# A change to a kernel

A Trainium2 kernel in raw Bass. Each change is traced through the code before it is run; then its result is given, and at the end why.

## The inputs

From the reference program:

~~~python
kernel_name = 'mk_perceiver_d2_seqx_r4_3369b1'
~~~

The reference program's inputs, by name, type and shape:

~~~text
x: float32 [2, 256, 256]
ctx_768: float32 [2, 4096, 192]
L0_xattn_Wq: float32 [256, 1024]
L0_xattn_Wk: float32 [192, 1024]
L0_xattn_Wv: float32 [192, 1024]
L0_xattn_Wo: float32 [1024, 256]
L0_xattn_bo: float32 [256]
L0_xattn_q_down: float32 [256, 32]
L0_xattn_q_up: float32 [32, 1024]
L0_xattn_q_alpha: float32 [1]
L0_xattn_k_down: float32 [192, 32]
L0_xattn_k_up: float32 [32, 1024]
L0_xattn_k_alpha: float32 [1]
L0_xattn_v_down: float32 [192, 32]
L0_xattn_v_up: float32 [32, 1024]
L0_xattn_v_alpha: float32 [1]
L0_xattn_o_down: float32 [1024, 32]
L0_xattn_o_up: float32 [32, 256]
L0_xattn_o_alpha: float32 [1]
L0_xattn_Wk_ipa: float32 [192, 1024]
L0_xattn_Wv_ipa: float32 [192, 1024]
L0_attn_W_in: float32 [1288, 256]
L0_attn_b_in: float32 [1288]
L0_attn_conv_w: float32 [768, 4]
L0_attn_conv_b: float32 [768]
L0_attn_dt_bias: float32 [8]
L0_attn_A_log: float32 [8]
L0_attn_D: float32 [8]
L0_attn_norm_w: float32 [512]
L0_attn_W_out: float32 [256, 512]
L0_attn_b_out: float32 [256]
L0_ffn_gate_w: float32 [8, 256]
L0_ffn_w_gate: float32 [8, 128, 256]
L0_ffn_w_up: float32 [8, 128, 256]
L0_ffn_w_down: float32 [8, 256, 128]
L1_xattn_Wq: float32 [256, 256]
L1_xattn_bq: float32 [256]
L1_xattn_Wk: float32 [192, 256]
L1_xattn_bk: float32 [256]
L1_xattn_Wv: float32 [192, 256]
L1_xattn_bv: float32 [256]
L1_xattn_Wo: float32 [256, 256]
L1_xattn_bo: float32 [256]
L1_xattn_ln_gamma: float32 [256]
L1_xattn_ln_beta: float32 [256]
L1_attn_w_q: float32 [256, 256]
L1_attn_w_k: float32 [256, 256]
L1_attn_w_v: float32 [256, 256]
L1_attn_w_o: float32 [256, 256]
L1_ffn_gate_w: float32 [8, 256]
L1_ffn_beta: float32 [8]
L1_ffn_gate_proj_w: float32 [8, 256, 512]
L1_ffn_up_proj_w: float32 [8, 256, 512]
L1_ffn_down_proj_w: float32 [8, 512, 256]
L1_ffn_shared_gate_w: float32 [1, 256, 512]
L1_ffn_shared_up_w: float32 [1, 256, 512]
L1_ffn_shared_down_w: float32 [1, 512, 256]
~~~

## The kernel

This version passes the check below. Parts that the changes do not touch are left out, as marked.

~~~python
from contextlib import ExitStack
import numpy as np
import concourse.bass as bass
from concourse import mybir
from concourse.alu_op_type import AluOpType as ALU
F32 = mybir.dt.float32
F32R = mybir.dt.float32r
U32 = mybir.dt.uint32
ACT = mybir.ActivationFunctionType
AX = mybir.AxisListType.X
P = 128
B = 2
L = 256
D = 256
T = B * L
TT = T // P
# ... lines 17 to 23 left out
class Core:
    def __init__(self, nc, ctx, args):
# ... lines 26 to 28 left out
        self.ident = self.sbuf(ctx, "ident", [P, P])
        self.ones = self.sbuf(ctx, "ones", [P, P])
        self.psum = ctx.enter_context(nc.psum_tensor("psum_banks", [P, 8, BANK], F32))
    def sbuf(self, ctx, name, shape, dtype=F32, side=None):
        return ctx.enter_context(self.nc.sbuf_tensor(self.unused(name), shape, dtype, side=side or "left"))
    def sem(self, ctx, name, lasting=False):
        semaphore = (self.program if lasting else ctx).enter_context(self.nc.semaphore(self.unused(name)))
        if not lasting:
            assert semaphore.num not in self.counted, "a semaphore that hasn't been cleared since its last use"
            self.counted.add(semaphore.num)
        return semaphore
    def clear_semaphores(self):
# ... lines 41 to 43 left out
        with self.nc.Block() as block:
            @block.gpsimd
            def _(pool):
                for first, last in zip(firsts, lasts):
# ... lines 48 to 54 left out
def setup(core, meanwhile):
    nc = core.nc
    with ExitStack() as ctx:
        x_in = core.sem(ctx, "x_in")
        zeroed = core.sem(ctx, "zeroed")
        with nc.Block() as block:
# ... lines 61 to 67 left out
            def _(pool):
                pool.memset(core.ident[:, :], 0.0).then_inc(zeroed, 1)
                pool.memset(core.ones[:, :], 1.0)
                pool.wait_ge(zeroed, 1)
                pool.affine_select(out=core.ident[:, :], in_=core.ident[:, :], compare_op=ALU.not_equal, fill=1.0,
                                   base=0, pattern=[[-1, P]], channel_multiplier=1)
def layernorm_transposed(core, xnT, tag, meanwhile=None):
    nc, psum = core.nc, core.psum
    with ExitStack() as ctx:
# ... lines 77 to 88 left out
        with nc.Block() as block:
# ... lines 90 to 116 left out
            def _(pe):
                for t in range(TT):
                    pe.wait_ge(xn_ready, t + 1)
                    for c in range(DC):
                        last = pe.transpose(psum[:, c, t * P:(t + 1) * P], xn[:, t, c * P:(c + 1) * P],
                                            core.ident[:, :])
# ... lines 123 to 159 left out
def l0_weights(core, w_parts, s, wk, wv, parts_stored):
    nc, psum = core.nc, core.psum
    wq, raw, up, down, alpha = s.wq, s.raw, s.up, s.down, s.alpha
    with ExitStack() as ctx:
# ... lines 164 to 173 left out
        with nc.Block() as block:
# ... lines 175 to 180 left out
            def _(pe):
                for semaphore, count in s.loads:
                    pe.wait_ge(semaphore, count)
                for i in range(6):
                    last = pe.transpose(psum[0:RANK, i // 4, i % 4 * P:(i % 4 + 1) * P], down[:, i, :], core.ident[:, :])
# ... lines 186 to 224 left out
def l0_queries(core, wq, xnT, qT, last, tokens):
    nc, psum = core.nc, core.psum
    with ExitStack() as ctx:
        q_done = core.sem(ctx, "q_done")
        q_kept = core.sem(ctx, "q_kept")
        with nc.Block() as block:
            @block.sync
            def _(sp):
                for dst, src in last.pairs:
                    sp.dma_start(dst, src).then_inc(last.arrived, 16)
                for step in range(tokens.SLOTS):
                    tokens.start(sp, step)
# ... lines 237 to 272 left out
def l0_last_weights_and_context(core, last, qT, p_ipaT, parts_stored, first_w, tokens, started, cA_hi, cA_lo, cB):
    nc, psum = core.nc, core.psum
    HK = H0 * IPA
    G, SLOTS, STEPS_C = tokens.G, tokens.SLOTS, tokens.STEPS
    tok, wA, wB = last.tok, last.wA, last.wB
    with ExitStack() as ctx:
# ... lines 279 to 284 left out
        top = core.sbuf(ctx, "s_ipa_max", [P, TT * H0])
# ... lines 286 to 303 left out
        with nc.Block() as block:
            @block.sync
            def _(sp):
# ... lines 307 to 310 left out
                for i in range(started, STEPS_C):
                    if i >= SLOTS:
                        sp.wait_ge(turned, i - SLOTS + 1)
                    tokens.start(sp, i)
# ... lines 315 to 318 left out
            def _(pe):
                def turn(i):
                    pe.wait_ge(tokens.arrived[i % SLOTS], 32 * (i // SLOTS + 1))
# ... lines 322 to 324 left out
                    turn_tokens(pe, core, 2 * (i % 2), tokens.tok[:, i % SLOTS, :, :]).then_inc(turned, 1)
                pe.wait_ge(last.arrived, 16 * len(last.pairs))
                pe.transpose(psum[:, 4, 0:B * IPA], tok[:, 0:P], core.ident[0:B * IPA, 0:B * IPA])
                pe.transpose(psum[0:CB, 4, B * IPA:2 * B * IPA], tok[:, P:CD],
                             core.ident[0:B * IPA, 0:B * IPA]).then_inc(tok_turned, 1)
                turn(0)
# ... lines 331 to 337 left out
                turn(1)
                pe.wait_ge(k_ready, 4)
                for b in range(B):
# ... lines 341 to 344 left out
                    turn(2 + b)
                for t in range(TT):
                    pe.wait_ge(sT_kept, t // 2 + 1)
                    done = pe.transpose(psum[:, 4, t * HK:(t + 1) * HK], sT[:, t * P:(t + 1) * P], core.ident[0:HK, 0:HK])
                done.then_inc(s_done, 1)
                for i in range(4, STEPS_C - 1):
                    turn(i)
                pe.wait_ge(soft, 5)
                for t in range(TT):
                    done = pe.transpose(psum[0:HK, 5, t * P:(t + 1) * P],
                                        e[:, t * H0:(t + 1) * H0, :].rearrange("p h k -> p (h k)"), core.ident[:, :])
                done.then_inc(p_turned, 1)
                turn(STEPS_C - 1)
            @block.vector
            def _(dve):
# ... lines 360 to 389 left out
                dve.tensor_reduce(top[:, :], sp, AX, ALU.max).then_inc(soft, 1)
                dve.wait_ge(soft, 1)
                dve.tensor_tensor(s[:, :, :], sp, top[:, :, None].to_broadcast([P, TT * H0, IPA]),
# ... lines 393 to 444 left out
def turn_tokens(pe, core, bank, tok):
    for g in range(4):
        for w in range(2):
            last = pe.transpose(core.psum[:, bank + w, g * P:(g + 1) * P], tok[:, g, w * P:(w + 1) * P], core.ident[:, :])
# ... lines 449 to 454 left out
        self.core, self.b = core, b
# ... lines 456 to 458 left out
        rows = slice(step * self.G * P, (step + 1) * self.G * P)
# ... lines 460 to 462 left out
FIRST_STEP = -1
LAST_STEP = UNITS * STEPS
# ... lines 465 to 478 left out
def steps_of_pieces():
    first, second, top, behind = ({g: [] for g in range(FIRST_STEP, LAST_STEP)} for _ in range(4))
    for m in range(1, UNITS):
        for c in range(CHUNKS):
            if (m, c) != (1, 0):
                second[key_step(m, c)].append(("keys", m, c))
            for i in range(2):
                top[max_step(m, c, i)].append(("max", m, c, i))
# ... lines 487 to 493 left out
    return first, second, top, behind
# ... lines 495 to 500 left out
def l0_attention(core, keep, late, first_w, cA_hi, cA_lo, cB, qT, p_ipaT):
# ... lines 502 to 507 left out
    first, second, top, behind = steps_of_pieces()
    in_bank0 = [("keys", 1, 0)] + [p for g in range(FIRST_STEP, LAST_STEP) for p in first[g] + second[g] + behind[g]]
    before_in_bank0 = dict(zip(in_bank0, [("keys", 0, CHUNKS - 2)] + in_bank0))
    wide = nc.dram_tensor("ctx_second_wide", (N, 2 * P), F32, kind="Internal").ap()
    with ExitStack() as ctx:
# ... lines 513 to 518 left out
        neg_max = core.sbuf(ctx, "neg_max", [P, 4])
# ... lines 520 to 525 left out
        sem = lambda n: core.sem(ctx, n)
# ... lines 527 to 570 left out
        with nc.Block() as block:
# ... lines 572 to 669 left out
            def _(dve):
# ... lines 671 to 705 left out
                def maxima(m):
                    dve.wait_ge(m_read, (m + 1) * CHUNKS * 2)
                    dve.tensor_reduce(neg_max[:, :], part_max[:, :, :, :].rearrange("p h t c -> p (h t) c"), AX,
# ... lines 709 to 768 left out
                for g in range(FIRST_STEP, LAST_STEP):
# ... lines 770 to 774 left out
                    for piece in top[g][:1] + second[g] + top[g][1:] if maximum_first(g) else second[g] + top[g]:
# ... lines 776 to 797 left out
            def _(pe):
# ... lines 799 to 806 left out
                def prepare(piece, alone=False):
# ... lines 808 to 849 left out
                    if kind in ("turn_a", "turn_b"):
                        c, part = piece[2], cA_lo if kind == "turn_a" else cB
                        pe.wait_ge(tok_in[c % 4], (c // 4 + 1) * 32)
                        for g in range(CHUNK // P):
                            tile = slice(c * CHUNK + g * P, c * CHUNK + (g + 1) * P)
                            last = pe.transpose(psum[:, bank, g * P:(g + 1) * P], part[:, tile].bitcast(F32), core.ident[:, :])
                        last.then_inc(turned, 1)
                def spread_maxima(m):
                    pe.wait_ge(max_ready, m + 1)
                    for i in range(2):
                        for h in range(2):
                            at = 2 * h + i
                            last = pe.matmul(psum[rows(h), 1, i * P:(i + 1) * P], neg_max[:, at:at + 1].to_broadcast([P, HD0]),
                                             core.ident[:, :], start=True, stop=True, tile_position=(0, HD0 * h))
# ... lines 864 to 918 left out
                def output_part(step):
                    ident = core.ident
                    if 1 <= step <= 8:
                        pe.wait_ge(o_kept, step)
                    if step in (0, 1):
                        if step == 0:
                            pe.wait_ge(wo_in, 16 * len(o.wo_pairs))
                        for i in range(4):
                            last = pe.transpose(psum[0:RANK, 0, i * P:(i + 1) * P], o.down[:, 4 * step + i, :], ident[:, :])
# ... lines 928 to 933 left out
                    if step == 6:
                        pe.wait_ge(ipa_in, 16 * len(o.ipa_pairs))
                        pe.transpose(psum[:, 0, 0:B * IPA], o.tok[:, 0:P], ident[0:B * IPA, 0:B * IPA])
                        pe.transpose(psum[0:CB, 0, B * IPA:2 * B * IPA], o.tok[:, P:CD],
                                     ident[0:B * IPA, 0:B * IPA]).then_inc(o_turned, 1)
# ... lines 939 to 972 left out
                for g in range(FIRST_STEP, LAST_STEP):
# ... lines 974 to 988 left out
                    for piece in top[g][:1]:
# ... lines 990 to 992 left out
                    for piece in top[g][1:]:
# ... lines 994 to 1002 left out
def l0_cross_attention(core, keep):
# ... lines 1004 to 1006 left out
    with ExitStack() as attention, ExitStack() as late:
# ... lines 1008 to 1011 left out
        with ExitStack() as early:
# ... lines 1013 to 1017 left out
            tokens = ContextLoads(core, early, 0)
# ... lines 1019 to 1022 left out
            l0_queries(core, w_qkv.wq, xnT, qT, last, tokens)
            l0_last_weights_and_context(core, last, qT, p_ipaT, parts_stored, first_w, tokens, tokens.SLOTS, cA_hi, cA_lo, cB)
# ... lines 1025 to 1034 left out
def turned_weights(core, items, tag, loads):
    nc, psum = core.nc, core.psum
    with ExitStack() as ctx:
        turned = core.sem(ctx, tag + "_w_turned")
        kept = [core.sem(ctx, f"{tag}_w_kept{i}") for i in range(2)]
        with nc.Block() as block:
            @block.tensor
            def _(pe):
                for semaphore, count in loads:
                    pe.wait_ge(semaphore, count)
                for i, (src, dst) in enumerate(items):
# ... lines 1046 to 1048 left out
                    pe.transpose(psum[0:cols, i % 8, 0:rows], src, core.ident[0:rows, 0:rows]).then_inc(turned, 1)
            @block.scalar
            def _(act):
                for i, (src, dst) in enumerate(items):
# ... lines 1053 to 1057 left out
            def _(dve):
                for i, (src, dst) in enumerate(items):
# ... lines 1060 to 1063 left out
def start_loads(core, ctx, pairs, tag):
# ... lines 1065 to 1078 left out
    return [(semaphore, 16 * len(lot)) for semaphore, lot in zip(arrived, lots)]
# ... lines 1080 to 1173 left out
def ssm_scan(core, s):
    nc, psum = core.nc, core.psum
    UNITS = B * SH
    with ExitStack() as ctx:
# ... lines 1178 to 1197 left out
        with nc.Block() as block:
# ... lines 1199 to 1213 left out
            def _(pe):
# ... lines 1215 to 1220 left out
                for t in range(TT):
                    if t >= 2:
                        pe.wait_ge(x_ready, t - 1)
                    for c in range(XT):
                        last = pe.transpose(psum[:, 2 + t % 2, c * P:(c + 1) * P], s.xbc[:, c, t * P:(t + 1) * P],
                                            core.ident[:, :])
# ... lines 1227 to 1387 left out
def l0_state_space(core, s):
    with ExitStack() as ctx:
# ... lines 1390 to 1398 left out
        items = [(s.w_in[:, t, c * P:(c + 1) * P], s.w_inT[:, c, t * P:(t + 1) * P])
                 for t in range(full) for c in range(DC)]
        items += [(s.w_in[0:SH, full, c * P:(c + 1) * P], s.w_inT[:, c, full * P:DPROJ]) for c in range(DC)]
        items += [(s.w_out[:, r, c * P:(c + 1) * P], s.w_outT[:, c, r * P:(r + 1) * P])
                  for r in range(DC) for c in range(XT)]
        turned_weights(core, items, "ssm", s.loads)
# ... lines 1405 to 1409 left out
def route(core, xnT, gate_w, beta, top, weight, tag):
    nc, psum = core.nc, core.psum
    with ExitStack() as ctx:
# ... lines 1413 to 1420 left out
        index_f = core.sbuf(ctx, tag + "_index_f", [P, TT, top])
        e = core.sbuf(ctx, tag + "_exp_logit", [P, TT, EX])
        sigmoid = core.sbuf(ctx, tag + "_sigmoid", [P, TT, EX])
        chosen = core.sbuf(ctx, tag + "_chosen", [P, top, TT, EX])
# ... lines 1425 to 1436 left out
        with nc.Block() as block:
# ... lines 1438 to 1447 left out
            def _(pe):
                pe.wait_ge(gate_in, loads)
                for c in range(DC):
                    last = pe.transpose(psum[:, 0, c * EX:(c + 1) * EX], gate[:, c * P:(c + 1) * P],
                                        core.ident[0:EX, 0:EX])
# ... lines 1453 to 1464 left out
            def _(dve):
# ... lines 1466 to 1488 left out
                dve.tensor_copy(index_f[:, :, :], index[:, :, 0:top]).then_inc(index_ready, 1)
# ... lines 1490 to 1494 left out
                for k in range(top):
                    for t in range(TT):
                        out = weight[:, t, :] if top == 1 else chosen[:, k, t, :]
                        dve.scalar_tensor_tensor(out, number[:, :], index_f[:, t, k:k + 1], sigmoid[:, t, :],
                                                 ALU.is_equal, ALU.mult).then_inc(picked, 1)
                if top == 2:
                    dve.wait_ge(picked, top * TT)
# ... lines 1502 to 1512 left out
def l0_mixture(core, s):
    nc, psum, a = core.nc, core.psum, core.args
    with ExitStack() as ctx:
# ... lines 1516 to 1519 left out
        items = []
        for e in range(EX):
            items += [(s.raw[:, k, e, c * P:(c + 1) * P], gate_upT[:, e, k, c, :]) for k in range(2) for c in range(DC)]
            items += [(s.raw_down[:, e, c, :], downT[:, e, c * P:(c + 1) * P]) for c in range(DC)]
        turned_weights(core, items, "moe0", s.loads)
        layernorm_transposed(core, xnT, "moe0")
        route(core, xnT, a["L0_ffn_gate_w"], None, 1, weight, "moe0")
        with ExitStack() as late:
# ... lines 1528 to 1540 left out
            with nc.Block() as block:
                @block.tensor
                def _(pe):
                    for t in range(TT):
                        last = pe.transpose(psum[0:EX, 0, t * P:(t + 1) * P], weight[:, t, :], core.ident[:, :])
                    last.then_inc(turned, 1)
                    pe.wait_ge(weightT_ready, 1)
                    def spread_weight(e):
                        if e >= 1:
                            pe.wait_ge(xs_ready, e)
                        pe.matmul(psum[:, 1, :], core.ident[0:EX, e:e + 1].to_broadcast([EX, P]), weightT[:, :],
# ... lines 1552 to 1614 left out
def fetch_expert(s, engine, slot, sources, at):
    for dst, src, k in zip((s.w_gu[:, slot, 0], s.w_gu[:, slot, 1], s.wd[:, slot]), sources, (DC, DC, MT)):
# ... lines 1617 to 1777 left out
H1, HD1 = 16, 16
GROUP = 4
GROUPS = H1 // GROUP
GD = GROUP * HD1
VW = HD1 + 1
HEAD_PAIRS = H1 // 2
SCALE1 = HD1 ** -0.5
NORM_EPS = 1e-12
def l1x_queries(core, s):
    nc, psum = core.nc, core.psum
    with ExitStack() as ctx:
# ... lines 1789 to 1795 left out
        q_hi = core.sbuf(ctx, "q1_normed_hi", [P, TT, H1, HD1], F32R)
        qn = core.sbuf(ctx, "q1_parts", [P, TT, H1, 4, HD1])
# ... lines 1798 to 1806 left out
        with nc.Block() as block:
            @block.tensor
            def _(pe):
# ... lines 1810 to 1814 left out
                for t in range(TT):
                    pe.wait_ge(qn_ready, 2 * t + 2)
                    for pair in range(HEAD_PAIRS):
                        last = pe.transpose(psum[:, pair, t * P:(t + 1) * P],
                                            qn[:, t, 2 * pair:2 * pair + 2, :, :].rearrange("p h a d -> p (h a d)"),
                                            core.ident[:, :])
# ... lines 1821 to 1825 left out
            def _(dve):
# ... lines 1827 to 1836 left out
                for t in range(TT):
                    dve.tensor_scalar(q_hi[:, t, :, :], s.Qp[:, t, :].rearrange("p (h d) -> p h d", d=HD1),
                                      norm[:, t:t + 1], None, ALU.mult).then_inc(q_hi_ready, 1)
                for t in range(TT):
                    dve.wait_ge(q_hi_ready, t + 1)
                    dve.tensor_copy(qn[:, t, :, 0:2, :],
                                    q_hi[:, t, :, None, :].bitcast(F32).to_broadcast([P, H1, 2, HD1])).then_inc(qn_ready, 1)
                    dve.scalar_tensor_tensor(qn[:, t, :, 2, :], s.Qp[:, t, :].rearrange("p (h d) -> p h d", d=HD1),
# ... lines 1845 to 1847 left out
                for pair in range(0, HEAD_PAIRS, 2):
                    dve.tensor_copy(s.q_parts[:, pair, :], psum[:, pair, :])
            @block.scalar
            def _(act):
# ... lines 1852 to 1857 left out
                for pair in range(1, HEAD_PAIRS, 2):
# ... lines 1859 to 1890 left out
def l1x_keys_values(core, b, s, keys, values, inv_norm, k_ready):
    nc, psum = core.nc, core.psum
    G = 4
    with ExitStack() as ctx:
# ... lines 1895 to 1900 left out
        sem = lambda n: core.sem(ctx, n)
# ... lines 1902 to 1916 left out
        with nc.Block() as block:
            @block.gpsimd
            def _(pool):
                pool.memset(values[:, :, :, :, HD1], 1.0)
# ... lines 1921 to 1942 left out
            def _(pe):
                passes = ((0, cA_hi), (1, cA_hi), (0, cA_lo), (2, cB), (3, cB))
                def turn(c, slot, i):
# ... lines 1946 to 1975 left out
                def chunk(c, slot, after, first=False):
                    project_keys(c, slot)
                    if after:
                        turn(c + 1, *after)
# ... lines 1980 to 1983 left out
                turn(0, 0, 0)
# ... lines 1985 to 1993 left out
            def _(act):
# ... lines 1995 to 2000 left out
                def keys_hi(c, d):
                    act.wait_ge(k_done, c * 2 + d + 1)
                    for half in range(2):
                        rows = slice(GD * half, GD * (half + 1))
# ... lines 2005 to 2026 left out
            def _(dve):
# ... lines 2028 to 2037 left out
                def keys_lo(c, d):
                    for half in range(2):
                        rows, other = slice(GD * half, GD * (half + 1)), slice(GD * (1 - half), GD * (2 - half))
# ... lines 2041 to 2045 left out
                def keep_values(c):
                    for half in range(2):
                        dve.wait_ge(v_done, c * 2 + half + 1)
                        for j in range(2):
                            last = dve.tensor_tensor(
                                values[:, :, bass.ds(c * G + 2 * half + j, 1), :, 0:HD1].rearrange("p g a h d -> p (g a) h d"),
                                psum[:, 4 + half, j * D:(j + 1) * D].rearrange("p (g h d) -> p g h d", h=GROUP, d=HD1),
                                s.bv[:, :].rearrange("p (g h d) -> p g h d", h=GROUP, d=HD1), ALU.add)
# ... lines 2054 to 2080 left out
def load_key_pairs(sp, s, keys, g, half, k_ready):
    cols = slice(half * HT * P, (half + 1) * HT * P)
    for r in range(GROUP):
        hi, lo = GD * (g % 2) + HD1 * r, GD * (1 - g % 2) + HD1 * r
        for i, row in enumerate((hi, lo, hi)):
            to = GD * (r % 2) + HD1 * i
            sp.dma_start(s.k_pairs[to:to + HD1, half, r // 2, :].bitcast(F32),
                         keys[row:row + HD1, g, cols].bitcast(F32)).then_inc(k_ready[half], 16)
def l1x_attention(core, b, s, keys, inv_norm, k_ready):
# ... lines 2090 to 2092 left out
    with ExitStack() as ctx:
        probs = core.sbuf(ctx, "probs1", [P, 4, GROUP, L])
        sem = lambda n: core.sem(ctx, n)
# ... lines 2096 to 2099 left out
        with nc.Block() as block:
# ... lines 2101 to 2121 left out
            def _(pe):
                def scores(step):
# ... lines 2124 to 2129 left out
                    for pair in range(2):
                        for h in range(2):
                            rows = slice(GD * h, GD * (h + 1))
# ... lines 2133 to 2153 left out
def l1x_output(core, s):
    nc, psum = core.nc, core.psum
    with ExitStack() as ctx:
        inv = core.sbuf(ctx, "o1_inv", [P, TT, H1])
# ... lines 2158 to 2165 left out
        sem = lambda n: core.sem(ctx, n)
# ... lines 2167 to 2169 left out
        with nc.Block() as block:
# ... lines 2171 to 2178 left out
            def _(pe):
                for t in range(TT):
                    for g in range(GROUPS):
                        last = pe.transpose(psum[:, t, g * P:(g + 1) * P], s.o_raw[:, g, t * P:(t + 1) * P], core.ident[:, :])
                    last.then_inc(turned, 1)
                for t in range(TT):
                    pe.wait_ge(o_ready, t + 1)
                    for c in range(DC):
                        last = pe.transpose(psum[:, 4 + c, t * P:(t + 1) * P], o[:, t, c * P:(c + 1) * P], core.ident[:, :])
# ... lines 2188 to 2194 left out
            def _(dve):
                for t in range(TT):
                    dve.wait_ge(turned, t + 1)
                    got = psum[:, t, :].rearrange("p (h w) -> p h w", w=32)
                    dve.reciprocal(inv[:, t, :], got[:, :, HD1]).then_inc(o_step, 1)
                    dve.wait_ge(o_step, t + 1)
                    dve.tensor_tensor(o[:, t, :].rearrange("p (h d) -> p h d", d=HD1), got[:, :, 0:HD1],
                                      inv[:, t, :, None].to_broadcast([P, H1, HD1]), ALU.mult).then_inc(o_ready, 1)
# ... lines 2203 to 2233 left out
def l1_cross_attention(core, ctx):
    s = Tiles()
    s.Qp = core.sbuf(ctx, "Qp", [P, TT, D])
    s.q_parts = core.sbuf(ctx, "q1_parts_turned", [P, HEAD_PAIRS, T], F32R)
# ... lines 2238 to 2264 left out
def fetch_l1_self_attention(core, ctx):
    a, s = core.args, Tiles()
    s.cos = core.sbuf(ctx, "rope_cos_t", [P, 2, HD1])
    s.sin = core.sbuf(ctx, "rope_sin_t", [P, 2, HD1])
# ... lines 2269 to 2275 left out
def l1_self_attention(core, s):
    nc, psum = core.nc, core.psum
    with ExitStack() as ctx:
# ... lines 2279 to 2282 left out
        items = []
        for i in range(4):
            for r in range(DC):
                for c in range(DC):
                    dst = woT[:, c, r * P:(r + 1) * P] if i == 3 else qkvT[:, c, i * D + r * P:i * D + (r + 1) * P]
                    items.append((s.raw[:, i, r, c * P:(c + 1) * P], dst))
        turned_weights(core, items, "self", s.loads)
        layernorm_transposed(core, xnT, "self")
        v_flat = core.sbuf(ctx, "v_self", [P, TT * H1 * VW + 16])
        v = v_flat[:, 0:TT * H1 * VW].rearrange("p (t h d) -> p t h d", t=TT, h=H1)
        turned_parts = core.sbuf(ctx, "qk_self_parts_turned", [P, 2, HEAD_PAIRS, T], F32R)
        with ExitStack() as mid:
            qk = core.sbuf(mid, "qk_rotated", [P, TT, 2 * D])
            qk_sin = core.sbuf(mid, "qk_sin", [P, TT, 2 * D])
            qk_hi = core.sbuf(mid, "qk_self_hi", [P, TT, 2 * H1, HD1], F32R)
            parts = core.sbuf(mid, "qk_self_parts", [P, TT, 2, H1, 4, HD1])
# ... lines 2299 to 2302 left out
            rounds = [(side, first) for first in (0, HEAD_PAIRS // 2) for side in range(2)]
            def turned_bank(r, i):
                return 4 * (1 - r % 2) + i
            def turned_to(r, i):
                side, first = rounds[r]
                return turned_parts[:, side, first + i, :]
            with nc.Block() as block:
                @block.gpsimd
                def _(pool):
                    pool.memset(parts[:, :, 0, :, 3, :], 0.0)
                    pool.memset(parts[:, :, 1, :, 3, 1:HD1], 0.0)
                    pool.memset(parts[:, :, 1, :, 3, 0:1], 1.0).then_inc(padded, 1)
                    pool.memset(v[:, :, :, HD1], 1.0)
                    pool.memset(v_flat[:, TT * H1 * VW:], 0.0)
# ... lines 2317 to 2320 left out
                def _(pe):
                    for t in range(TT):
                        if t >= 2:
                            pe.wait_ge(rotated, 3 * (t - 1))
                            pe.wait_ge(v_kept, t - 1)
                        for c in range(DC):
                            last = pe.matmul(psum[:, t % 2, :], xnT[:, c, t * P:(t + 1) * P], qkvT[:, c, 0:2 * D], start=c == 0, stop=c == DC - 1)
                        last.then_inc(qk_done, 1)
                        for c in range(DC):
                            last = pe.matmul(psum[:, 2 + t % 2, 0:D], xnT[:, c, t * P:(t + 1) * P], qkvT[:, c, 2 * D:3 * D], start=c == 0, stop=c == DC - 1)
                        last.then_inc(v_done, 1)
                    pe.wait_ge(padded, 1)
                    for r, (side, first) in enumerate(rounds):
                        if r == 1:
                            pe.wait_ge(rotated, 3 * TT)
                            pe.wait_ge(v_kept, TT)
                        if r >= 2:
                            pe.wait_ge(kept[0], 2 * (r - 1))
                            pe.wait_ge(kept[1], 2 * (r - 1))
                        for t in range(TT):
                            if r == 0:
                                pe.wait_ge(hi_spread, 2 * (t + 1))
                                pe.wait_ge(lo_ready, 2 * (t + 1))
                            for i in range(HEAD_PAIRS // 2):
                                last = pe.transpose(psum[:, turned_bank(r, i), t * P:(t + 1) * P],
                                                    parts[:, t, side, 2 * (first + i):2 * (first + i) + 2, :, :].rearrange("p h a d -> p (h a d)"),
                                                    core.ident[:, :])
                        last.then_inc(turned, 1)
                @block.scalar
                def _(act):
                    def spread_hi(t):
                        act.wait_ge(hi_ready, t + 1)
                        act.activation(parts[:, t, 0, :, 0:2, :], qk_hi[:, t, 0:H1, None, :].bitcast(F32).to_broadcast([P, H1, 2, HD1]),
                                       ACT.Copy).then_inc(hi_spread, 1)
                        k_slots = parts[:, t, 1, :, :, :].rearrange("p h (s two) d -> p h s two d", two=2)[:, :, :, 0, :]
                        act.activation(k_slots, qk_hi[:, t, H1:2 * H1, None, :].bitcast(F32).to_broadcast([P, H1, 2, HD1]),
                                       ACT.Copy).then_inc(hi_spread, 1)
                    for t in range(TT):
                        act.wait_ge(v_done, t + 1)
                        act.activation(v[:, t, :, 0:HD1], psum[:, 2 + t % 2, 0:D].rearrange("p (h d) -> p h d", d=HD1),
                                       ACT.Copy).then_inc(v_kept, 1)
                        if t >= 1:
                            spread_hi(t - 1)
                    spread_hi(TT - 1)
                    for r in range(len(rounds)):
                        act.wait_ge(turned, r + 1)
                        for i in range(2):
                            act.activation(turned_to(r, i), psum[:, turned_bank(r, i), :], ACT.Copy).then_inc(kept[0], 1)
                @block.vector
                def _(dve):
                    def rotate(t):
                        dve.wait_ge(qk_done, t + 1)
                        got = psum[:, t % 2, :].rearrange("p (h d) -> p h d", d=HD1)
                        pairs = psum[:, t % 2, :].rearrange("p (h d two) -> p h d two", d=HD1 // 2, two=2)
                        out = qk_sin[:, t, :].rearrange("p (h d two) -> p h d two", d=HD1 // 2, two=2)
                        signed = sin[:, t % 2, :].rearrange("p (d two) -> p d two", two=2)
                        dve.tensor_tensor(qk[:, t, :].rearrange("p (h d) -> p h d", d=HD1), got,
                                          cos[:, t % 2, None, :].to_broadcast([P, 2 * H1, HD1]), ALU.mult).then_inc(rotated, 1)
                        for part in range(2):
                            dve.tensor_tensor(out[:, :, :, part], pairs[:, :, :, 1 - part],
                                              signed[:, None, :, part].to_broadcast([P, 2 * H1, HD1 // 2]),
                                              ALU.mult).then_inc(rotated, 1)
                    def split(t):
                        whole = qk[:, t, :].rearrange("p (h d) -> p h d", d=HD1)
                        dve.wait_ge(summed, t + 1)
                        dve.tensor_copy(qk_hi[:, t, :, :], whole).then_inc(hi_ready, 1)
                        dve.wait_ge(hi_ready, t + 1)
                        for side, slot in ((0, 2), (1, 1)):
                            heads = slice(side * H1, (side + 1) * H1)
                            dve.tensor_tensor(parts[:, t, side, :, slot, :], whole[:, heads, :], qk_hi[:, t, heads, :].bitcast(F32),
                                              ALU.subtract).then_inc(lo_ready, 1)
                    for t in range(TT):
                        rotate(t)
                        if t >= 1:
                            split(t - 1)
                    split(TT - 1)
                    for r in range(len(rounds)):
                        dve.wait_ge(turned, r + 1)
                        for i in range(2, 4):
                            dve.tensor_copy(turned_to(r, i), psum[:, turned_bank(r, i), :]).then_inc(kept[1], 1)
# ... lines 2401 to 2413 stand in the diff
        o = core.sbuf(ctx, "self_o", [P, TT, D])
        oT = core.sbuf(ctx, "self_oT", [P, DC, T])
        sem = lambda n: core.sem(ctx, n)
        s_done, max_ready, neg_ready, p_ready, pv_done, kept, inv_ready, o_ready, back, o_turned, oT_ready, y_done = (
            sem("self_" + n) for n in ("scores_done", "max_ready", "neg_ready", "probs_ready", "pv_done", "o_kept",
                                       "inv_ready", "o_ready", "o_back", "o_turned", "oT_ready", "y_done"))
        neg_in = sem("self_neg_max_in")
        ready = {"top": max_ready, "turn": neg_ready, "exp": p_ready}
        SLOTS = 3
        def bank_of(i):
            return 2 + 2 * (i % SLOTS)
        with nc.Block() as block:
            @block.sync
            def _(sp):
# ... lines 2428 to 2438 stand in the diff
                    item, bank = items[i], bank_of(i)
                    if i >= SLOTS:
                        other = items[i - SLOTS]
                        pe.wait_ge(ready[other[0]], count[other])
                    if item[0] == "turn":
                        b = item[1]
# ... lines 2445 to 2456 stand in the diff
                            for h in range(2):
                                rows = slice(GD * h, GD * (h + 1))
                                last = pe.matmul(psum[:, bank + h, pair * L:(pair + 1) * L], turned_parts[rows, still, 2 * g + pair, tile],
                                                 turned_parts[rows, moving, 2 * g + pair, whole], start=True, stop=True)
                    last.then_inc(s_done, 1)
                def weigh(item):
                    _, b, g, k = item
                    n = count[item] - 1
                    group = b * GROUPS + g
                    pe.wait_ge(p_ready, n + 1)
                    if k == 0 and group >= 2:
                        pe.wait_ge(kept, group - 1)
                    for r in range(GROUP):
                        at = ((b * QT + k) * H1 + g * GROUP + r) * VW
                        last = pe.matmul(psum[32 * r:32 * r + 32, group % 2, 0:L], v_flat[:, at:at + 32],
                                         probs[:, n % 4, r % 2 * 2 + r // 2, :], start=k == 0, stop=k == QT - 1,
                                         tile_position=(0, 32 * r))
                    last.then_inc(pv_done, 1)
                scores(0)
                scores(1)
                for i, item in enumerate(items):
                    if i + 2 < len(items):
                        scores(i + 2)
                    if item[0] == "exp":
                        weigh(item)
                pe.wait_ge(kept, B * GROUPS)
                for t in range(TT):
                    for g in range(GROUPS):
                        last = pe.transpose(psum[:, t, g * P:(g + 1) * P], o_raw[:, g, t * P:(t + 1) * P], core.ident[:, :])
                    last.then_inc(back, 1)
                for t in range(TT):
                    pe.wait_ge(o_ready, t + 1)
                    for c in range(DC):
                        last = pe.transpose(psum[:, 6 + c, t * P:(t + 1) * P], o[:, t, c * P:(c + 1) * P], core.ident[:, :])
                last.then_inc(o_turned, 1)
                pe.wait_ge(oT_ready, DC)
                for t in range(TT):
                    for c in range(DC):
                        last = pe.matmul(psum[:, t, 0:D], oT[:, c, t * P:(t + 1) * P], woT[:, c, :], start=c == 0, stop=c == DC - 1)
                    last.then_inc(y_done, 1)
            @block.scalar
            def _(act):
                for i, item in enumerate(items):
                    bank = bank_of(i)
                    if item[0] == "exp":
                        n = count[item] - 1
                        act.wait_ge(s_done, i + 1)
                        if n >= 4:
                            act.wait_ge(pv_done, n - 3)
                        act.activation(probs[:, n % 4, :, :], psum[:, bank:bank + 2, :].rearrange("p t (a q) -> p (t a) q", q=L),
                                       ACT.Exp, scale=SCALE1).then_inc(p_ready, 1)
                    if item[0] == "turn":
                        b = item[1]
                        act.wait_ge(s_done, i + 1)
                        act.activation(neg_turned[:, b * L:(b + 1) * L], psum[0:H1, bank, 0:L], ACT.Copy).then_inc(neg_ready, 1)
            @block.vector
            def _(dve):
                def keep(item):
                    _, b, g, k = item
                    if k == QT - 1:
                        dve.wait_ge(pv_done, count[item])
                        dve.tensor_copy(o_raw[:, g, b * L:(b + 1) * L], psum[:, (b * GROUPS + g) % 2, 0:L]).then_inc(kept, 1)
                for i, item in enumerate(items):
                    bank = bank_of(i)
# ... lines 2521 to 2527 stand in the diff
                        keep(items[i - 3])
                for item in items[-3:]:
                    keep(item)
                for t in range(TT):
                    dve.wait_ge(back, t + 1)
                    got = psum[:, t, :].rearrange("p (h w) -> p h w", w=32)
                    dve.reciprocal(inv[:, t, :], got[:, :, HD1]).then_inc(inv_ready, 1)
                    dve.wait_ge(inv_ready, t + 1)
                    dve.tensor_tensor(o[:, t, :].rearrange("p (h d) -> p h d", d=HD1), got[:, :, 0:HD1],
                                      inv[:, t, :, None].to_broadcast([P, H1, HD1]), ALU.mult).then_inc(o_ready, 1)
                dve.wait_ge(o_turned, 1)
                for c in range(DC):
                    dve.tensor_copy(oT[:, c, :], psum[:, 6 + c, :]).then_inc(oT_ready, 1)
                for t in range(TT):
                    dve.wait_ge(y_done, t + 1)
                    dve.tensor_tensor(core.x[:, t, :], core.x[:, t, :], psum[:, t, 0:D], ALU.add)
def store(core, out):
    nc = core.nc
    with ExitStack() as ctx:
        stored = core.sem(ctx, "stored")
        with nc.Block() as block:
            @block.sync
            def _(sp):
                sp.dma_start(out.rearrange("b (t p) d -> p (b t) d", p=P), core.x[:, :, :]).then_inc(stored, 16)
                sp.wait_ge(stored, 16)
def perceiver(nc, args, out):
    with ExitStack() as ctx:
        core = Core(nc, ctx, args)
        with ExitStack() as layer:
            w_state_space, w_mixture = l0_cross_attention(core, layer)
            core.clear_semaphores()
            l0_state_space(core, w_state_space)
            core.clear_semaphores()
            l0_mixture(core, w_mixture)
            core.clear_semaphores()
        with ExitStack() as layer:
            w_self, w_mixture = l1_cross_attention(core, layer)
            core.clear_semaphores()
            l1_self_attention(core, w_self)
            core.clear_semaphores()
            l1_mixture(core, w_mixture)
        store(core, out)
def rope_tables():
    rates = np.power(10000.0, np.arange(8) / 8.0).astype(np.float32)
    angle = (np.arange(L, dtype=np.float32)[:, None] * rates[None, :]).astype(np.float64)
    cos, sin = np.cos(angle).astype(np.float32), np.sin(angle).astype(np.float32)
    return np.repeat(cos, 2, 1), np.stack([-sin, sin], -1).reshape(L, 16)
def kernel(**inputs):
    import concourse.bacc as bacc
    from concourse.bass_utils import run_bass_kernel_spmd
    nc = bacc.Bacc("TRN2", target_bir_lowering=False, num_devices=1)
    cos, sin = rope_tables()
    arrays, args = {}, {}
    for name, value in {**inputs, "rope_cos": cos, "rope_sin": sin}.items():
        value = np.ascontiguousarray(value)
        arrays["in_" + name] = value
        args[name] = nc.dram_tensor("in_" + name, value.shape, mybir.dt.from_np(value.dtype), kind="ExternalInput").ap()
    out = nc.dram_tensor("out", (B, L, D), F32, kind="ExternalOutput").ap()
    perceiver(nc, args, out)
    result = run_bass_kernel_spmd(nc, [arrays], core_ids=[0])
    return result.results[0]["out"]
~~~

## The check

Each version is built for the chip and then run in the instruction-level simulator with its race detector on. The run must end, and the outputs must be finite and agree with the reference within bounds. A version can fail by a data race, a semaphore race, a deadlock, NaN or inf, wrong values, a read of memory that it has not written, or a refusal by the build. The simulator fills memory that was never written with NaN and refuses most reads of bytes that still belong to an earlier tile. The race detector takes semaphore waits and drains, with what follows from them, as order. Queue order serves between TensorE's matmuls and transposes, except in the row-tile case below; on another engine it does not order a compute instruction's write after an earlier compute instruction's read, whatever the distance. It also counts as data races, when nothing orders them, two engines on one PSUM bank and 32-partition quadrant, reads included; two matmuls from different row tiles of one tiling mode into one bank and quadrant; and two Pool instructions in which different Q7 cores both read or both write the same 16 partitions, the cores being counted from each operand's start partition. A wait on an engine's compute instruction covers its earlier compute instructions. Most reads of SBUF or PSUM bytes last written under another tensor's name are refused, padding included.

## Change 1, to the kernel above

~~~diff
--- before.py
+++ after.py
@@ -2401,13 +2401,10 @@
         QT = L // P
         tops = [[("top", b, t, g) for t in range(QT) for g in range(GROUPS)] for b in range(B)]
         exps = [[("exp", b, g, k) for g in range(GROUPS) for k in range(QT)] for b in range(B)]
-        items = tops[0] + [("turn", 0)] + tops[1][:3]
-        for e, top in zip(exps[0], tops[1][3:]):
-            items += [e, top]
-        items += [("turn", 1)] + exps[0][len(tops[1]) - 3:] + exps[1]
+        items = tops[0] + [("turn", 0)] + tops[1] + [("turn", 1)] + exps[0] + exps[1]
         count = {item: sum(other[0] == item[0] for other in items[:i + 1]) for i, item in enumerate(items)}
         probs = core.sbuf(ctx, "self_probs", [P, 4, GROUP, L])
-        neg_max = core.sbuf(ctx, "self_neg_max", [P, TT, 2, HEAD_PAIRS])
+        neg_max = core.sbuf(ctx, "self_neg_max", [P, TT, HEAD_PAIRS, 2])
         neg_turned = core.sbuf(ctx, "self_neg_max_turned", [H1, T], F32R)
         o_raw = core.sbuf(ctx, "self_o_raw", [P, GROUPS, T])
         inv = core.sbuf(ctx, "self_inv", [P, TT, H1])
@@ -2428,11 +2425,9 @@
                 for b in range(B):
                     tokens = slice(b * L, (b + 1) * L)
                     sp.wait_ge(neg_ready, b + 1)
-                    for h in range(2):
-                        row = GD * h + 3 * HD1
-                        for j in range(HEAD_PAIRS):
-                            sp.dma_start(turned_parts[row:row + 1, 0, j, tokens].bitcast(F32),
-                                         neg_turned[h * HEAD_PAIRS + j:h * HEAD_PAIRS + j + 1, tokens].bitcast(F32)).then_inc(neg_in, 16)
+                    for j in range(HEAD_PAIRS):
+                        rows = turned_parts[3 * HD1:3 * HD1 + GD + 1:GD, 0, j, tokens]
+                        sp.dma_start(rows.bitcast(F32), neg_turned[2 * j:2 * j + 2, tokens].bitcast(F32)).then_inc(neg_in, 16)
             @block.tensor
             def _(pe):
                 def scores(i):
@@ -2445,12 +2440,12 @@
                         pe.wait_ge(max_ready, (b + 1) * len(tops[0]))
                         for t in range(QT):
                             last = pe.transpose(psum[0:H1, bank, t * P:(t + 1) * P],
-                                                neg_max[:, b * QT + t, :, :].rearrange("p h j -> p (h j)"), core.ident[:, :])
+                                                neg_max[:, b * QT + t, :, :].rearrange("p j h -> p (j h)"), core.ident[:, :])
                     else:
                         kind, b, x, y = item
                         g, at = (y, x) if kind == "top" else (x, y)
                         if kind == "exp":
-                            pe.wait_ge(neg_in, 16 * H1 * (b + 1))
+                            pe.wait_ge(neg_in, 16 * HEAD_PAIRS * (b + 1))
                         tile, whole = slice(b * L + at * P, b * L + (at + 1) * P), slice(b * L, (b + 1) * L)
                         still, moving = (0, 1) if kind == "top" else (1, 0)
                         for pair in range(2):
@@ -2521,7 +2516,7 @@
                     if item[0] == "top":
                         _, b, t, g = item
                         dve.wait_ge(s_done, i + 1)
-                        dve.tensor_reduce(neg_max[:, b * QT + t, :, 2 * g:2 * g + 2],
+                        dve.tensor_reduce(neg_max[:, b * QT + t, 2 * g:2 * g + 2, :].rearrange("p j h -> p h j"),
                                           psum[:, bank:bank + 2, :].rearrange("p h (a k) -> p h a k", k=L), AX, ALU.max,
                                           negate=True).then_inc(max_ready, 1)
                     if i >= 3 and items[i - 3][0] == "exp":
~~~

### Trace

1. The hunks, in order.
- Hunk 1a: `items` becomes `tops[0] + turn0 + tops[1] + turn1 + exps[0] + exps[1]`. This touches `count`, `bank_of` and every wait on `s_done`, `ready`, `pv_done` and `neg_in`.
- Hunk 1b: `neg_max` goes from `[P, TT, 2, HEAD_PAIRS]` to `[P, TT, HEAD_PAIRS, 2]`.
- Hunk 2: SP issues 8 two-row DMAs per batch instead of 16 one-row ones, each adding 16 to `neg_in`. Destination rows of `turned_parts` are `3*HD1 : 3*HD1+GD+1 : GD`.
- Hunk 3: the turn reads `neg_max` flattened as `(j h)`, and the exp wait becomes `16 * HEAD_PAIRS * (b + 1)`.
- Hunk 4: the DVE `tensor_reduce` output is a permuted view of `neg_max`.

2. Item order. L=256, P=128, so QT=2; GROUPS=4. Each `tops[b]` has 8 items and each `exps[b]` has 8. Indices: tops0 0-7, turn0 8, tops1 9-16, turn1 17, exps0 18-25, exps1 26-33. Before the change, turn0 was 8, three tops were 9-11, exps0[0] was 12 and turn1 was 22, after five exps of batch 0.

3. Could the new order deadlock? PE runs `scores(i + 2)` before `weigh(items[i])`. `scores(8)` waits `max_ready` 8, which needs `s_done` 8 from `scores(7)`, already issued. `scores(17)` waits for `max_ready` 16; `scores(16)` is before it. `scores(18)` waits on item 15 (`max_ready` 15) and on `neg_in` 128. SP reaches its b=0 DMAs on `neg_ready` 1, given by ACT after `s_done` 9. `scores(20)` needs item 17, `neg_ready` 2. `weigh(18)` needs `p_ready` 1, from ACT after `s_done` 19. For n=4, ACT waits `pv_done` 1, and PE in group 2 waits `kept` 1. DVE does that keep (item 19, k=1) at i=22 after `pv_done` 2. The last keeps come from `items[-3:]`. No cycle.

4. PSUM banks. Slots are banks 2-3, 4-5 and 6-7. Turn1 has 17%3=2, so bank 6; item 14 held it, and PE waits `max_ready` 14 (8 + 6). Turn0 has bank 6 as well, after item 5. Item 11 takes bank 6 after `neg_ready` 1; item 20 takes it after `neg_ready` 2. The PV banks 0 and 1 are guarded by `kept >= group - 1`. Closed.

5. Does the layout map each head to the right row? DVE output `[:, t, 2g:2g+2, :]` viewed as `p h j` is [128, 2, 2], against the reduced input (h, a), where bank+h holds pair a. So element (2g+a, h) holds head pair 2g+a, half h. Flattened `(j h)` gives row 2j+h after the transpose, at partitions 0 to 15. SP takes rows 2j and 2j+1 to destination rows 48 and 112 (the slice 48:113:64 has two members). That is 64h+48, slot 3 of half h, the same targets as the removed line `GD * h + 3 * HD1`. The values agree.

6. Legality. The DVE output keeps partitions in dim 0 and has element steps inside the partition, which is allowed in SBUF. The PE operand is a contiguous run of 16 elements. The stepped partition slice belongs to a DMA, and its partition step is in dim 0, the place from which the Trainium skill's DMA page says the DGE takes the partition. Both sides are [2, 256]. All of `neg_max` is written before its reads: 2 x 4 items per batch, each covering 2 pairs by 2 halves.

7. Do the DMAs into `turned_parts` clash with top matmuls, which read side 0 rows 48 and 112 as part of `rows`? Batch 0 columns 0-255: the DMAs follow `neg_ready` 1, which follows turn0, which waits all 8 maxima of batch 0. Batch 1 columns 256-511 follow turn1 likewise. Tops of batch 1 read other columns than the b=0 DMAs write. Closed.

8. The counts of `neg_in`. Per batch 8 DMAs x 16 = 128, so b=0 waits 128 and b=1 waits 256. The sums match 16 * HEAD_PAIRS * (b + 1). The remaining question is whether only batch 0's DMAs can supply the 128.

9. SP's order is: wait `neg_ready` 1, issue eight b=0 DMAs, wait `neg_ready` 2, issue eight b=1 DMAs. Nothing there waits for `neg_in`. `neg_ready` 2 comes from ACT after `s_done` 18, which is turn1 on PE. In the old order PE reached turn1 (22) only after `scores(12)` had waited for the full batch 0 count. So the b=1 DMAs were ordered behind that wait, through PE, ACT and SP.

10. In the new order PE issues turn1 as `scores(17)` and meets its first `neg_in` wait in `scores(18)`. The turn1 increment of `s_done` does not depend on that wait. ACT can raise `neg_ready` to 2, and SP can start b=1 DMAs, while PE has not yet passed `wait_ge(neg_in, 128)`. Increments of batch 1 can then meet the wait in place of a b=0 DMA still in flight. The Trainium skill's DMA page warns of exactly this: two DMAs in flight on one semaphore, with completion not FIFO per issuing engine.

11. Does another edge close it? Slot waits at 18 and 19 are on `max_ready` 15 and 16, which say nothing of DMA completion. The slot wait of `scores(20)` is on `neg_ready` 2, still not on `neg_in`. ACT's turn1 reads PSUM and writes `neg_turned` columns 256-511, without waiting for batch 0's transfers. No printed wait orders batch 1's increments after the wait at 128. The later wait for 256 is the total of all increments and is sound.

12. The consequence is also a possible stale read: the exp matmul at 18 reads row 48 or 112 of batch 0 while its DMA might be unfinished. In the likely timing batch 0's DMAs are long done, since nine items separate turn0 from turn1, so values would probably come out right. The flaw is in the semaphore order, which the detector judges whatever the timing.

13. Weighing: deadlock, banks, layout, shapes and first writes close. What stays open is `pe.wait_ge(neg_in, 16 * HEAD_PAIRS * (b + 1))` at b=0, with batch 1 increments unordered against it on every schedule. The data race on `turned_parts` follows from the same gap and ranks second. The forecast is a semaphore race on `neg_in`.

Verdict before the run: it fails with a semaphore race (chance of passing: 5 in 100).

### Result

The version failed with a semaphore race.

~~~text
SemaphoreRace: SP (I-20451) increments semaphore 203:self_neg_max_in from 128 to 144 and is not ordered after PE (I-20548)'s wait for it >= 128, which can be met by SP (I-20442) (incremented it to 16), SP (I-20443) (incremented it to 32), SP (I-20444) (incremented it to 48), SP (I-20445) (incremented it to 64), SP (I-20446) (incremented it to 80), SP (I-20447) (incremented it to 96), SP (I-20448) (incremented it to 112), SP (I-20449) (incremented it to 128) and also by SP (I-20443) (incremented it to 32), SP (I-20444) (incremented it to 48), SP (I-20445) (incremented it to 64), SP (I-20446) (incremented it to 80), SP (I-20447) (incremented it to 96), SP (I-20448) (incremented it to 112), SP (I-20449) (incremented it to 128) and this update: on hardware the wait may pass after either.
~~~

## Trying a fix

Step 10 found it: SP I-20451 is the first batch 1 DMA (128 to 144), and PE I-20548 is the batch 0 exp wait for 128. Batch 1 must start after the eight counted increments, I-20442 to I-20449; a wait on SP supplies this and keeps the item order.

~~~diff
--- before.py
+++ after.py
@@ -2426,4 +2426,6 @@
                     tokens = slice(b * L, (b + 1) * L)
                     sp.wait_ge(neg_ready, b + 1)
+                    if b >= 1:
+                        sp.wait_ge(neg_in, 16 * HEAD_PAIRS * b)
                     for j in range(HEAD_PAIRS):
                         rows = turned_parts[3 * HD1:3 * HD1 + GD + 1:GD, 0, j, tokens]
~~~

At b=1 SP waits for 16 * 8 = 128, which only batch 0 can supply, so every later increment follows the counted ones and PE's wait is exact. SP waits on transfers it has already issued, so no deadlock arises. No space or semaphore is added. The small risk left is a wrong value or data race that the first fault hid; the row mapping and bank guards recount correctly. Chance of passing: 92 in 100.

The patched version passed the check.

The run confirms that the `sp.wait_ge` at b=1 closes the reported race and that no second fault fails the check; the patched version was not run on a chip. The wait cures the fault but adds more order than the data need: the batches' transfers share no bytes, yet batch 1's DMAs can no longer overlap batch 0's. The "must" of the try is too strict: a semaphore for each batch would also keep batch 1's increments out of PE's count. The change's item order, layout and two-row DMAs stay.

## Why change 1 failed

An uncounted increment is safe if ordered after the wait or after the increments counted; the simulator's check applies this. `scores(12)`, ahead of turn1 at 22, once gave the first order. The Trainium skill's DMA page shows the chip's risk: by its rule for k, a two-row DMA likely uses k = 2, so 14 of its 16 increments wait for no data, and PE could read a row whose maxima have not landed; not run.

The trace in hindsight. Steps 9 to 11 decided it and hold. The result settles step 8's question: batch 1's increments could supply part of the count.

Step 12 is false in "nine items separate turn0 from turn1": items 9 to 16, eight of them, lie between 8 and 17. Its "values would probably come out right" is a guess about timing, and no run shows it.

The data race on `turned_parts` that step 13 ranks second was not reported. It would have the same cause, and in the patched version batch 1 cannot add to `neg_in` until batch 0's DMAs have landed.

To carry over. When work is reordered around DMA groups that share one cumulative semaphore, check that some wait still keeps the later group's DMAs from starting before the earlier group's partial count has been reached or waited for.
